# A change to a kernel

A Trainium2 kernel in raw Bass. Each change is traced through the code before it is run; then its result is given, and at the end why.

## The inputs

The reference program's inputs, by name, type and shape:

~~~text
x: float32 [6250, 256]
src: int32 [206250]
dst: int32 [206250]
L0_gnn_W: float32 [256, 256]
L0_gnn_attn_l: float32 [4, 64]
L0_gnn_attn_r: float32 [4, 64]
L0_gnn_bias: float32 [256]
L0_mix_Wq: float32 [256, 256]
L0_mix_bq: float32 [256]
L0_mix_Wk: float32 [256, 256]
L0_mix_bk: float32 [256]
L0_mix_Wv: float32 [256, 256]
L0_mix_bv: float32 [256]
L0_mix_Wo: float32 [256, 256]
L0_mix_bo: float32 [256]
L0_mix_W1: float32 [256, 1024]
L0_mix_b1: float32 [1024]
L0_mix_W2: float32 [1024, 256]
L0_mix_b2: float32 [256]
L0_mix_ln1_g: float32 [256]
L0_mix_ln1_b: float32 [256]
L0_mix_ln2_g: float32 [256]
L0_mix_ln2_b: float32 [256]
L0_ffn_router_w1: float32 [256, 128]
L0_ffn_router_b1: float32 [128]
L0_ffn_router_w2: float32 [128, 6]
L0_ffn_router_b2: float32 [6]
L0_ffn_expert_w1: float32 [6, 256, 256]
L0_ffn_expert_b1: float32 [6, 256]
L0_ffn_expert_w2: float32 [6, 256, 256]
L0_ffn_expert_b2: float32 [6, 256]
L0_ffn_expert_w3: float32 [6, 256, 256]
L0_ffn_expert_b3: float32 [6, 256]
~~~

## The kernel

This version passes the check below. Parts that the changes do not touch are left out, as marked.

~~~python
from contextlib import ExitStack
import concourse.bass as bass
from concourse import mybir
N, D, E, H, HD = 6250, 256, 206250, 4, 64
P = 125
NT = N // P
TE = 128
PAIR = 2
NP = -(-E // (TE * PAIR))
EPAD = NP * PAIR * TE
BATCH = 4
BODY = 4
SLOTS = BATCH * BODY
SB = BATCH // PAIR
ROUNDS = -(-(NP + NT) * PAIR // SLOTS)
CH = -(-(ROUNDS * SLOTS // PAIR + 4) // 128)
ROW = D + H
NCB = NT + 1
# ... lines 19 to 21 left out
NE = 6
MT = 2
NJ = NT // MT
# ... lines 25 to 33 left out
BATCHES = ROUNDS * BODY
DEPTH = 4
assert N == NT * P and NP == 2 * HALF and NT % AU == 0 and KV_ROUNDS + NT + DEPTH - 1 < ROUNDS and BODY == 4
class Chain:
    def __init__(self, engine, semaphore):
        self.engine, self.semaphore, self.base, self.n = engine, semaphore, 0, 0
    def start(self, base):
        self.base, self.n = base, 0
    def __call__(self, instruction):
        self.n += 1
        instruction.then_inc(self.semaphore, 1)
        self.engine.wait_ge(self.semaphore, self.base + self.n)
# ... lines 46 to 48 left out
def past(engine, semaphore, value):
    if not isinstance(value, int) or value > 0:
        engine.wait_ge(semaphore, value)
def gps_layer(nc, x, src, dst, gW, attn_l, attn_r, gbias, Wq, bq, Wk, bk, Wv, bv, Wo, bo, W1, b1, W2, b2,
# ... lines 53 to 58 left out
    ds = bass.ds
    feat_d = nc.dram_tensor("feat_d", (N, ROW), fp32, kind="Internal").ap()
# ... lines 61 to 67 left out
    ctx, raw, edge, tables, early, mixer, experts = [ExitStack() for _ in range(7)]
    with ctx:
        def sb(name, shape, dt=fp32, where=ctx):
            return where.enter_context(nc.sbuf_tensor(name, shape, dt))
        def sem(name):
            return ctx.enter_context(nc.semaphore(name))
        ident = sb("ident", [128, 128])
        ones = sb("ones", [128, 128])
        zero = sb("zero", [128, ROW])
# ... lines 77 to 81 left out
        rows = sb("rows", [128, 9, D])
        BK, BV, BO, B2, G1, E1, G2, E2, GB = range(9)
# ... lines 84 to 87 left out
        acc = sb("acc", [P, NCB * ROW])
# ... lines 89 to 105 left out
        blk = sb("blk", [1, CH * 128 + SB], i32, edge)
# ... lines 107 to 110 left out
        first = sb("first", [1, NP], i32, tables)
# ... lines 112 to 122 left out
        G = sb("G", [128, SLOTS, ROW], fp32, edge)
        idx = sb("idx", [128, SLOTS], i32, edge)
        S = sb("S", [128, BODY, BATCH, P], fp32, edge)
# ... lines 126 to 131 left out
        fe = sb("fe", [P, AU, ROW], fp32, early)
# ... lines 133 to 159 left out
        xh = [sb(f"x{n}h", [128, NE, 2, D], half, experts) for n in (1, 2, 3)]
        xl = [sb(f"x{n}l", [128, NE, 2, D], half, experts) for n in (1, 2, 3)]
        mb = sb("mb", [P, MT, D], fp32, experts)
        mx = sb("mx", [P, 2, MT, D], fp32, experts)
        mf = sb("mf", [P, MT, D], fp32, experts)
        me = sb("me", [P, MT, D], fp32, experts)
        mfT = sb("mfT", [128, 2, MT * P], fp32, experts)
        ms = sb("ms", [128, 2, 2, MT * P], half, experts)
# ... lines 168 to 174 stand in the diff
        s_turn = sem("s_turn")
        s_const = sem("s_const")
        s_vconst = sem("s_vconst")
        s_kload = sem("s_kload")
# ... lines 179 to 218 left out
        s_acc = sem("s_acc")
# ... lines 220 to 260 left out
        s_och = sem("s_och")
        s_rch = sem("s_rch")
        s_r2ch = sem("s_r2ch")
        s_mch = sem("s_mch")
# ... lines 265 to 270 stand in the diff
        m_mv = sem("m_mv")
        m_sd = sem("m_sd")
        m_f = sem("m_f")
        m_fT = sem("m_fT")
        m_fe = sem("m_fe")
# ... lines 276 to 282 left out
        m_wt = sem("m_wt")
        m_wT = sem("m_wT")
        m_we = sem("m_we")
        m_bb = sem("m_bb")
        m_c = sem("m_c")
        m_cl = sem("m_cl")
        m_s = sem("m_s")
# ... lines 290 to 296 left out
        m_oa = sem("m_oa")
        m_st = sem("m_st")
        m_ch = sem("m_ch")
        block = ctx.enter_context(nc.Block())
        def settle(engine):
            engine.sem_inc(s_turn, 1)
        @block.sync
        def _(sp):
            with nc.allow_non_contiguous_dma("first destination of each pair, biases by partition"):
                sp.dma_start(first[:, :], dst2[:, 0:1].rearrange("t e -> e t")).then_inc(s_first, 16)
# ... lines 307 to 311 left out
            def load_x(t, u):
                sp.dma_start(xin[:, u, :], x[ds(t * P, P), :]).then_inc(s_xin[u], 16)
# ... lines 314 to 319 left out
            sp.dma_start(blk[:, SB:], blk_d[:, :]).then_inc(s_blk, 16)
            def store_xn(i, u):
                t = i * AU + u
                sp.wait_ge(s_xn, t + 1)
                sp.dma_start(xn_d[ds(t * P, P), :], xn[:, u, :]).then_inc(s_xns[u], 16)
                sp.wait_ge(s_xs, t + 1)
                sp.dma_start(xx_d[ds(t * P, P), :], xs[:, u, :]).then_inc(s_xss[u], 16)
            with sp.Fori(0, NT // AU - 1) as i:
# ... lines 328 to 332 left out
            vectors = [(rows[:, n, :], v.partition_broadcast(128)) for n, v in
# ... lines 334 to 352 left out
            assert len(wl) + len(nl) == WLOADS and len(kl) == KLOADS
# ... lines 354 to 357 left out
            with nc.allow_non_contiguous_dma("biases by partition"):
# ... lines 359 to 365 left out
            with sp.Fori(0, KV_ROUNDS) as i:
                for u in range(2):
                    sp.wait_ge(s_kmm[u], i)
                    sp.dma_start(xm[:, u, :], xT_d[ds((i * 2 + u) * 128, 128), :]).then_inc(s_kx[u], 16)
            sp.wait_ge(s_kmm[0], KV_ROUNDS)
            def load_xm(m):
                past(sp, s_pq, m)
                sp.dma_start(xm[:, 0, :], xT_d[ds(m * 128, 128), :]).then_inc(s_xm, 16)
            def load_xr(m):
                past(sp, s_res, m)
                sp.dma_start(xr[:, :], xn_d[ds(m * P, P), :]).then_inc(s_xr, 16)
            def load_xo(m):
                past(sp, s_o, m)
                sp.dma_start(xo[:, :], xx_d[ds(m * P, P), :]).then_inc(s_xo, 16)
            def store_base(m):
                sp.wait_ge(s_o, m + 1)
                sp.dma_start(base_d[ds(m * P, P), :], ob[:, :]).then_inc(s_os, 16)
# ... lines 383 to 390 left out
            with sp.Fori(0, NT - 4) as i:
# ... lines 392 to 401 left out
            def load_base(j):
                sp.wait_ge(m_x, j)
                sp.dma_start(mb[:, :, :], base_d[ds(j * MT * P, MT * P), :].rearrange("(s p) n -> p s n", p=P)
                             ).then_inc(m_b, 16)
            def store_out(j):
                sp.wait_ge(m_oa, MT * NE * (j + 1))
                sp.dma_start(out[ds(j * MT * P, MT * P), :].rearrange("(s p) n -> p s n", p=P), mx[:, 1, :, :]
                             ).then_inc(m_st, 16)
            sp.wait_ge(s_acc, SB * (BATCHES + 1))
            load_base(0)
            load_base(1)
            with sp.Fori(0, NJ - 2) as j:
                store_out(j)
                load_base(j + 2)
            store_out(NJ - 2)
            store_out(NJ - 1)
            sp.wait_ge(m_st, 16 * NJ)
        @block.gpsimd
        def _(pool):
# ... lines 421 to 430 left out
            pool.memset(acc[:, :], 0.0).then_inc(s_const, 1)
# ... lines 432 to 440 left out
            with pool.Fori(0, NT // AU) as i:
                for u in range(AU):
                    pool.wait_ge(s_xn, i * AU + u + 1)
                    pool.wait_ge(s_xss[u], i * 16)
                    pool.tensor_tensor(xs[:, u, :], xin[:, u, :], xn[:, u, :], ALU.add).then_inc(s_xs, 1)
# ... lines 446 to 449 left out
            def gather(bt, k):
                pool.wait_ge(s_idx[bt], k + 1)
                settle(pool)
# ... lines 453 to 456 left out
            for bt in range(BODY):
                gather(bt, 0)
            with pool.Fori(0, ROUNDS - 1) as k:
# ... lines 460 to 465 stand in the diff
                act.wait_ge(s_mv, i + 1)
                act.activation(rstd[:, 0, :], mv[:, :, 1], ACT.Sqrt, bias=eps[0:P, :]).then_inc(s_sd, 1)
            def block_T(i, u):
                t = i * AU + u
                act.wait_ge(s_xt, t + 1)
                past(act, s_xts[u], i * 32)
                act.activation(xT[:, u, :], bank[4 + u % 2][:, 0:2 * P], ACT.Copy).then_inc(s_xte, 1)
                act.wait_ge(s_xte, t + 1)
                act.dma_start(xT_d[ds(t * 128, 128), :], xT[:, u, :]).then_inc(s_xts[u], 16)
            def features(i, u):
                t = i * AU + u
                act.wait_ge(s_f, t + 1)
                act.activation(nodes[:, ds(t, 1), :].rearrange("p t h -> p (t h)"),
                               bank[6 + u % 2][0:P, D:ROW + H], ACT.Copy)
                act.activation(fe[:, u, :], bank[6 + u % 2][0:P, 0:ROW], ACT.Copy).then_inc(s_fe, 1)
                act.wait_ge(s_fe, t + 1)
                act.dma_start(feat_d[ds(t * P, P), :], fe[:, u, :]).then_inc(s_xts[u], 16)
            def first_round(i, last):
                block_T(i, 0)
                for u in range(AU):
                    if u + 1 < AU:
                        block_T(i, u + 1)
                    elif not last:
# ... lines 489 to 492 left out
            with act.Fori(0, NT // AU - 1) as i:
                first_round(i, False)
            first_round(NT // AU - 1, True)
            def indices(bt, k):
                act.activation(idx[:, bt * BATCH:(bt + 1) * BATCH],
                               srct[:, ds(k * (SLOTS // PAIR) + bt * SB, SB), :].rearrange("p s u -> p (s u)"),
# ... lines 499 to 502 left out
            def edge_weights(n, bt):
                act.wait_ge(s_arg, n + 1)
                act.activation(G[:, bt * BATCH:(bt + 1) * BATCH, D:ROW], arg[:, 2, :, :], ACT.Exp
# ... lines 506 to 525 left out
            with act.Fori(0, KV_ROUNDS) as i:
# ... lines 527 to 534 left out
            def queries_in(m):
                act.wait_ge(s_pq, m + 1)
                past(act, s_pa, m)
# ... lines 538 to 544 left out
            def attention_T(m):
                act.wait_ge(s_pT, m + 1)
                past(act, s_po, m)
# ... lines 548 to 555 left out
            def norm_T(m):
                act.wait_ge(s_fy, m + 1)
                past(act, s_fh, m * 2)
                act.activation(yT[:, :, :].rearrange("p c n -> p (c n)"), bank[4][:, 0:2 * P], ACT.Copy
                               ).then_inc(s_yT, 1)
            def keep_norm(m):
                act.wait_ge(s_y, m + 1)
                past(act, s_r2, m)
                act.activation(y[:, 1, :], y[:, 0, :], ACT.Copy).then_inc(s_yc, 1)
            def hidden(m, half):
                act.wait_ge(s_fh, m * 2 + half + 1)
                past(act, s_fw if half else s_fa, m)
# ... lines 568 to 595 left out
            with act.Fori(DEPTH - 1, NT) as i:
# ... lines 597 to 599 left out
            with act.Fori(KV_ROUNDS + NT + DEPTH - 1, ROUNDS - 1) as k:
# ... lines 601 to 604 left out
            def elu_exp(j, s):
                act.wait_ge(m_em, j * MT + s + 1)
                act.activation(me[:, s, :], me[:, s, :], ACT.Exp).then_inc(m_ee, 1)
            def row_deviations(j):
                act.wait_ge(m_mv, j + 1)
                act.activation(mw[:, :, 1, 0:1], mw[:, :, 0, 1:2], ACT.Sqrt, bias=eps[0:P, :]).then_inc(m_sd, 1)
            def rows_T(j):
                act.wait_ge(m_fT, j + 1)
                past(act, m_cl, j)
                act.activation(mfT[:, :, :].rearrange("p c n -> p (c n)"), bank[0][:, 0:2 * MT * P],
                               ACT.Copy).then_inc(m_fe, 1)
# ... lines 616 to 618 left out
            def router_exps(j):
                act.wait_ge(m_lm, j + 1)
                act.activation(mw[:, :, 3, 0:NE], mw[:, :, 2, 0:NE], ACT.Exp).then_inc(m_le, 1)
            def top_exps(j):
                act.wait_ge(m_d, j + 1)
                act.activation(mw[:, :, 8, 0:1], mw[:, :, 7, 0:1], ACT.Exp).then_inc(m_de, 1)
            def weights_T(j):
                act.wait_ge(m_wT, j + 1)
                past(act, m_bb, j)
# ... lines 628 to 633 stand in the diff
                done, at_bank, bias, done_r, done_l = (
                    (m_h1, 3, eb1c, m_h1r, m_h1l), (m_h2, 4, eb2c, m_h2r, m_h2l))[layer]
                act.wait_ge(done, j * NE + e + 1)
                past(act, done_l, j * NE + e)
                for to in (hid[:, layer, :, :], hs[:, layer, e % 2, 0, :, :]):
                    for c in range(2):
                        last = act.activation(to[:, c, :], bank[at_bank][:, c * MT * P:(c + 1) * MT * P],
# ... lines 641 to 667 stand in the diff
            act.wait_ge(s_acc, SB * (BATCHES + 1))
            for e in range(2):
                weights_high(e)
            for s in range(MT):
                elu_exp(0, s)
            row_deviations(0)
# ... lines 674 to 685 stand in the diff
        def _(dve):
            dve.memset(ones[:, :], 1.0)
            dve.memset(zero[:, :], 0.0)
            dve.memset(eps[:, :], EPS)
            dve.memset(nodes[:, :, :], 0.0)
            dve.memset(blk[:, 0:SB], 0)
            dve.memset(kvbd[:, :, :], 0.0).then_inc(s_vconst, 1)
            tab = Chain(dve, s_tab)
            dve.wait_ge(s_gload, 48)
            for c in range(2):
                for a in range(2):
                    tab(dve.tensor_tensor(prod[:, a, :], wext[:, c, 0:D], lr[:, a, :], ALU.mult))
                    tab(dve.tensor_reduce(wext[:, c, D + a * H:D + (a + 1) * H],
                                          prod[:, a, :].rearrange("p (h d) -> p h d", h=H), AX, ALU.add))
            assert tab.n == WEXT_LINKS
            dve.wait_ge(s_first, 16)
            tab(dve.tensor_copy(pos[:, 0, :], first[:, :]))
            tab(dve.tensor_scalar(pos[:, 0, :], pos[:, 0, :], 0.5, 1.0 / P, ALU.add, ALU.mult))
            tab(dve.tensor_scalar(first[:, :], pos[:, 0, :], -0.5, None, ALU.add))
            dve.wait_ge(s_const, 5)
            dve.tensor_tensor(pos[:, 0, :], first[:, :], pos[:, 1, :], ALU.add).then_inc(s_pos, 1)
            dve.wait_ge(s_tpe, 1)
            for c in range(CH):
                for b in range(2):
                    tab(dve.tensor_scalar(below[:, :], bank[b][:, 0:HALF], step[:, c:c + 1], 0.0,
                                          ALU.is_le, ALU.add, accum_out=count[:, b, c:c + 1]))
            tab(dve.scalar_tensor_tensor(out=tpair[:, 0, :], in0=count[:, 0, :], scalar=-1.0, in1=count[:, 1, :],
                                         op0=ALU.add, op1=ALU.add))
# ... lines 714 to 716 left out
            tab(dve.tensor_scalar(tpair[:, 2, :], tpair[:, 1, :], float(P), None, ALU.mult))
            tab(dve.tensor_copy(tpi[:, 0, :], tpair[:, 0, :]))
            dve.tensor_copy(tpi[:, 1, :], tpair[:, 1, :]).then_inc(s_tix, 1)
            ch = Chain(dve, s_ach)
            with dve.Fori(0, NT // AU) as i:
# ... lines 722 to 726 left out
                settle(dve)
# ... lines 728 to 731 left out
                ch(dve.reciprocal(rstd[:, 1, :], rstd[:, 0, :]))
                for u in range(AU):
# ... lines 734 to 736 left out
                    dve.tensor_scalar(xn[:, u, :], xin[:, u, :], mv[:, u, 0:1], rstd[:, 1, u:u + 1],
                                      ALU.subtract, ALU.mult).then_inc(s_xn, 1)
# ... lines 739 to 751 left out
            nch = Chain(dve, s_nch)
# ... lines 753 to 757 left out
            dve.tensor_scalar(gmax[0:H, 8:8 + H], ident[0:H, 0:H], gmax[0:H, 5:6], None, ALU.mult).then_inc(s_gm, 1)
# ... lines 759 to 762 left out
            nch(dve.tensor_tensor(one[:, :, 0:H], nodes[:, :, H:2 * H],
                                  gmax[0:P, 12:16].unsqueeze(1).to_broadcast([P, NCB, H]), ALU.add))
            nch(dve.tensor_copy(nodes[:, :, 0:H], nodes[:, :, H:2 * H]))
            nch(dve.scalar_tensor_tensor(out=nodes[:, :, H:2 * H], in0=one[:, :, 0:H], scalar=0.2,
                                         in1=one[:, :, 0:H], op0=ALU.mult, op1=ALU.max))
# ... lines 768 to 778 left out
            def one_hots(n, ring):
                columns = dstt[:, ds(n * SB, SB), :].rearrange("p s u -> p (s u)")
                dve.tensor_tensor(S[:, ring, :, :], iota[:, :].unsqueeze(1).to_broadcast([128, BATCH, P]),
                                  columns.unsqueeze(2).to_broadcast([128, BATCH, P]), ALU.is_equal
                                  ).then_inc(s_S, 1)
            def packed(pair):
                return dve.value_load(pack[0:1, 0, ds(pair, 1)], min_val=0, max_val=PACK ** 4 - 1)
            def add_sums(n, blocks):
                for q, b in enumerate(blocks):
                    dve.wait_ge(s_sum, n * SB + q + 1)
                    if not isinstance(n, int) or n * SB + q > 0:
                        dve.wait_ge(s_acc, n * SB + q)
                    dve.tensor_tensor(acc[:, ds(b * ROW, ROW)], bank[2 + q][0:P, 0:ROW],
                                      acc[:, ds(b * ROW, ROW)], ALU.add).then_inc(s_acc, 1)
            zch = Chain(dve, s_zch)
            def exponents(n, bt, rounds):
# ... lines 795 to 799 left out
                zch(dve.tensor_tensor(arg[:, 0, :, :], slots[:, :, D:ROW], er[:, :, 0:H], ALU.add))
                zch(dve.scalar_tensor_tensor(out=arg[:, 1, :, :], in0=arg[:, 0, :, :], scalar=0.2,
                                             in1=arg[:, 0, :, :], op0=ALU.mult, op1=ALU.max))
                dve.tensor_tensor(arg[:, 2, :, :], arg[:, 1, :, :], er[:, :, H:2 * H], ALU.subtract
                                  ).then_inc(s_arg, 1)
            def messages(n, bt):
# ... lines 806 to 808 left out
                dve.tensor_tensor(features, features,
                                  slots[:, :, D:ROW].unsqueeze(3).to_broadcast([128, BATCH, H, HD]), ALU.mult
                                  ).then_inc(s_msg, 1)
            ahead = {}
            def edges(k, bt, last=False):
                n = k * BODY + bt
                if bt % 2 == 0:
                    ahead[0] = packed(k * 2 + bt // 2)
# ... lines 817 to 820 left out
                if not last or bt + 3 < BODY:
                    dve.wait_ge(s_sum, n * SB + SB)
# ... lines 823 to 844 left out
            def keys_in(i, u):
# ... lines 846 to 849 left out
                dve.tensor_tensor(vb[:, u, :, 0:128], bank[4][0:P, D:2 * D].rearrange("p (c n) -> p c n", c=2),
                                  rows[0:P, BV, :].rearrange("p (c n) -> p c n", c=2), ALU.add)
                kch(dve.tensor_tensor(kb[:, u, :], bank[4][0:P, 0:D], rows[0:P, BK, :], ALU.add))
                dve.tensor_scalar(ke[:, u, :], kb[:, u, :], 0.0, None, ALU.min).then_inc(s_km, 1)
            def keys_phi(i, u):
                dve.wait_ge(s_ke, i * 2 + u + 1)
                dve.scalar_tensor_tensor(out=kb[:, u, :], in0=kb[:, u, :], scalar=0.0, in1=ke[:, u, :],
                                         op0=ALU.max, op1=ALU.add).then_inc(s_kp, 1)
            with dve.Fori(0, KV_ROUNDS) as i:
# ... lines 859 to 875 left out
            mch = Chain(dve, s_mch)
# ... lines 877 to 879 left out
            def queries_phi(m):
                dve.wait_ge(s_qe, m + 1)
                dve.scalar_tensor_tensor(out=qb[:, :, :], in0=qb[:, :, :], scalar=0.0, in1=qe[:, :, :],
                                         op0=ALU.max, op1=ALU.add).then_inc(s_qp, 1)
            def attention(m):
                dve.wait_ge(s_pa, m + 1)
                past(dve, s_pT, m)
# ... lines 887 to 889 left out
                mch(dve.tensor_scalar(z.rearrange("p (c h) -> p c h", c=2), both[:, :, 128:128 + H], 1e-6, None,
                                      ALU.add))
                mch(dve.reciprocal(z, z))
                dve.tensor_tensor(at[:, :].rearrange("p (c h d) -> p c h d", c=2, h=H),
                                  both[:, :, 0:128].rearrange("p c (h d) -> p c h d", h=H),
                                  z.rearrange("p (c h) -> p c h", c=2).unsqueeze(3).to_broadcast([P, 2, H, MD]),
                                  ALU.mult).then_inc(s_at, 1)
            rch = [Chain(dve, s_rch), Chain(dve, s_r2ch)]
            def moments(k, m, bias, column, mean_var):
# ... lines 899 to 901 left out
                rch[k](dve.tensor_tensor(res[:, k, :], res[:, k, :], rows[0:P, bias, :], ALU.add))
                rch[k](dve.bn_stats(zs[:, 32 + 8 * k:38 + 8 * k], res[:, k, :]))
                settle(dve)
                dve.bn_aggr(zs[:, column:column + 2], zs[:, 32 + 8 * k:38 + 8 * k]).then_inc(mean_var, 1)
            nln = [Chain(dve, s_lch), Chain(dve, s_l2ch)]
            def reciprocals(i):
                dve.wait_ge(s_sdm, i)
                dve.reciprocal(zs[:, 22:24], zs[:, 20:22]).then_inc(s_rs, 1)
                dve.wait_ge(s_rs, i + 1)
            def norm(k, m, gain, shift, to):
                mean = 16 + 2 * k
                nln[k].start(m)
                nln[k](dve.scalar_tensor_tensor(out=res[:, k, :], in0=res[:, k, :], scalar=zs[:, mean:mean + 1],
                                                in1=rows[0:P, gain, :], op0=ALU.subtract, op1=ALU.mult))
                return dve.scalar_tensor_tensor(out=to, in0=res[:, k, :], scalar=zs[:, 22 + k:23 + k],
                                                in1=rows[0:P, shift, :], op0=ALU.mult, op1=ALU.add)
            def first_residual(m):
                dve.wait_ge(s_po, m + 1)
                dve.wait_ge(s_xr, (m + 1) * 16)
                dve.tensor_tensor(res[:, 0, :], bank[5][0:P, 0:D], xr[:, :], ALU.add).then_inc(s_res, 1)
                dve.wait_ge(s_res, m + 1)
                moments(0, m, BO, 16, s_mv1)
            def first_norm(m):
                past(dve, s_fy, m)
                past(dve, s_yc, m)
                norm(0, m, G1, E1, y[:, 0, :]).then_inc(s_y, 1)
            def second_residual(m):
                dve.wait_ge(s_fw, m + 1)
                dve.wait_ge(s_yc, m + 1)
                past(dve, s_o, m)
                dve.tensor_tensor(res[:, 1, :], bank[6][0:P, 0:D], y[:, 1, :], ALU.add).then_inc(s_r2, 1)
            och = Chain(dve, s_och)
            def result(m):
                past(dve, s_os, m * 16)
# ... lines 936 to 938 left out
                dve.tensor_tensor(ob[:, :], ob[:, :], xo[:, :], ALU.add).then_inc(s_o, 1)
# ... lines 940 to 965 left out
            with dve.Fori(DEPTH - 1, NT) as i:
# ... lines 967 to 969 left out
            with dve.Fori(KV_ROUNDS + NT + DEPTH - 1, ROUNDS - 1) as k:
                for bt in range(BODY):
                    edges(k, bt)
            for bt in range(BODY):
                edges(ROUNDS - 1, bt, last=True)
# ... lines 975 to 1003 stand in the diff
                for s in range(MT):
                    last = dve.bn_aggr(mw[:, s, 0, 0:2], mw[:, s, 10, 0:6])
                last.then_inc(m_mv, 1)
            def norm_rows(j):
                dve.wait_ge(m_sd, j + 1)
                mc(dve.reciprocal(mw[:, :, 1, 1:2], mw[:, :, 1, 0:1]))
                for s in range(MT):
                    last = dve.tensor_scalar(mf[:, s, :], mx[:, 0, s, :], mw[:, s, 0, 0:1], mw[:, s, 1, 1:2],
                                             ALU.subtract, ALU.mult)
                last.then_inc(m_f, 1)
            def logits_low(j):
                dve.wait_ge(m_l, j + 1)
                logits = bank[2][0:P, 0:MT * 8].rearrange("p (s n) -> p s n", s=MT)[:, :, 0:NE]
                mc(dve.tensor_tensor(mw[:, :, 2, 0:NE], logits,
                                     rb2r[0:P, :].unsqueeze(1).to_broadcast([P, MT, NE]), ALU.add))
                mc(dve.tensor_reduce(mw[:, :, 1, 2:3].rearrange("p s n -> p (s n)"), mw[:, :, 2, 0:NE], AX, ALU.max))
                dve.tensor_tensor(mw[:, :, 2, 0:NE], mw[:, :, 2, 0:NE],
                                  mw[:, :, 1, 2:3].to_broadcast([P, MT, NE]), ALU.subtract).then_inc(m_lm, 1)
            def top_two(j):
                dve.wait_ge(m_le, j + 1)
                mc(dve.tensor_reduce(mw[:, :, 1, 3:4].rearrange("p s n -> p (s n)"), mw[:, :, 3, 0:NE], AX, ALU.add))
                mc(dve.reciprocal(mw[:, :, 1, 4:5], mw[:, :, 1, 3:4]))
                mc(dve.tensor_tensor(mw[:, :, 3, 0:NE], mw[:, :, 3, 0:NE],
                                     mw[:, :, 1, 4:5].to_broadcast([P, MT, NE]), ALU.mult))
                for s in range(MT):
                    settle(dve)
                    mc(dve.max(mw[:, s, 4, :], mw[:, s, 3, :]))
                    settle(dve)
                    mc(dve.max_index(mi[:, s, :], mw[:, s, 4, :], mw[:, s, 3, :]))
                dve.tensor_tensor(mw[:, :, 7, 0:1], mw[:, :, 4, 1:2], mw[:, :, 4, 0:1], ALU.subtract
                                  ).then_inc(m_d, 1)
            def routing_weights(j):
                dve.wait_ge(m_de, j + 1)
                mc(dve.tensor_copy(mw[:, :, 5, :], mi[:, :, :]))
                mc(dve.tensor_scalar(mw[:, :, 8, 1:2], mw[:, :, 8, 0:1], 1.0, None, ALU.add))
                mc(dve.reciprocal(mw[:, :, 8, 2:3], mw[:, :, 8, 1:2]))
                mc(dve.tensor_tensor(mw[:, :, 8, 3:4], mw[:, :, 8, 0:1], mw[:, :, 8, 2:3], ALU.mult))
                for s in range(MT):
# ... lines 1042 to 1065 stand in the diff
                dve.tensor_tensor(ms[:, 1, :, :], mfT[:, :, :], ms[:, 0, :, :], ALU.subtract).then_inc(m_cl, 1)
            def hidden_low(j, e, layer):
                dve.wait_ge((m_h1r, m_h2r)[layer], j * NE + e + 1)
                dve.tensor_tensor(hs[:, layer, e % 2, 1, :, :], hid[:, layer, :, :], hs[:, layer, e % 2, 0, :, :],
                                  ALU.subtract).then_inc((m_h1l, m_h2l)[layer], 1)
            def weights_low(e):
                for layer, w in enumerate((x1, x2, x3)):
# ... lines 1073 to 1125 stand in the diff
            pe.wait_ge(s_const, 5)
            pe.wait_ge(s_pos, 1)
            for b in range(2):
                last = pe.matmul(bank[b][:, 0:HALF], ones[0:1, :], pos[:, 0, b * HALF:(b + 1) * HALF],
# ... lines 1130 to 1140 left out
            with pe.Fori(0, NT // AU) as i:
                block_T(i, 0)
                for u in range(AU):
# ... lines 1144 to 1148 left out
                    for c in range(2):
                        last = pe.matmul(bank[6 + u % 2][0:P, 0:ROW + H], xT[:, u, c * P:(c + 1) * P], wext[:, c, :],
# ... lines 1151 to 1172 left out
            def packed(pair):
                return pe.value_load(pack[0:1, 1, ds(pair, 1)], min_val=0, max_val=PACK ** 4 - 1)
            def logits(n, par, blocks):
                pe.wait_ge(s_ste, n + 1)
                for q, b in enumerate(blocks):
                    for j in range(q * PAIR, (q + 1) * PAIR):
                        for part in range(3):
                            last = pe.matmul(bank[1][:, j * 2 * H:(j + 1) * 2 * H],
                                             ST[0:P, par, j * TE:(j + 1) * TE],
                                             nodep[:, part, ds(b * (2 * H), 2 * H)],
                                             start=(part == 0), stop=(part == 2))
                last.then_inc(s_er, 1)
            ahead = {}
            def edges(k, bt, last=False, beside=()):
                n = k * BODY + bt
                if not last or bt + 1 < BODY:
# ... lines 1189 to 1191 left out
                    else:
                        now = ahead[0]
                    logits(n + 1, (bt + 1) % 2, [unpack(now, (bt + 1) % 2 * SB + q) for q in range(SB)])
# ... lines 1195 to 1199 left out
                if bt == 0 or (bt == 2 and not last):
                    ahead[0] = packed(k * 2 + bt // 2 + 1)
                pe.wait_ge(s_msg, n + 1)
                for q in range(SB):
                    pe.wait_ge(s_acc, n * SB + q + 1)
                    for u in range(PAIR):
                        j = q * PAIR + u
                        done = pe.matmul(bank[2 + q][0:P, 0:ROW], S[:, bt, j, :], G[:, bt * BATCH + j, :],
# ... lines 1208 to 1214 left out
            logits(0, 0, [unpack(blocks_0, q) for q in range(SB)])
            pe.wait_ge(s_ste, 1)
            transposes(1, 1)
            for q in range(SB):
                pe.matmul(bank[2 + q][0:P, 0:ROW], zero[:, 0:P], zero[:, :], start=True, stop=True
# ... lines 1220 to 1236 left out
            with pe.Fori(0, KV_ROUNDS) as i:
# ... lines 1238 to 1244 left out
            def queries(m):
                pe.wait_ge(s_xm, (m + 1) * 16)
                past(pe, s_h, m * 2 - 4)
# ... lines 1248 to 1252 left out
            def attend(m):
                pe.wait_ge(s_qp, m + 1)
                past(pe, s_res, m)
# ... lines 1256 to 1259 left out
            def attention_T(m):
                pe.wait_ge(s_at, m + 1)
                past(pe, s_yT, m)
# ... lines 1263 to 1277 left out
            def hidden(m, half, newest):
                pe.wait_ge(s_yT, m + 1)
                if half == 0:
                    past(pe, s_r2, m)
                elif newest is not None:
# ... lines 1283 to 1318 left out
            with pe.Fori(DEPTH - 1, NT) as i:
# ... lines 1320 to 1322 left out
            with pe.Fori(KV_ROUNDS + NT + DEPTH - 1, ROUNDS - 1) as k:
                for bt in range(BODY):
                    edges(k, bt)
            for bt in range(BODY):
# ... lines 1327 to 1333 stand in the diff
                                            mf[:, s, c * 128:(c + 1) * 128], ident[0:P, 0:P])
                last.then_inc(m_fT, 1)
            def router_1(j):
                pe.wait_ge(m_fe, j + 1)
                for c in range(2):
                    last = pe.matmul(bank[1][:, 0:MT * P], r1[:, c, :], mfT[:, c, :], start=(c == 0), stop=(c == 1))
# ... lines 1340 to 1346 stand in the diff
                last.then_inc(m_l, 1)
# ... lines 1348 to 1359 stand in the diff
            def hidden_layer(out_bank, w, e, parts, low, low_count, done):
                pe.wait_ge(low, low_count)
                products = [(p, part, c) for p, part in ((xh[w], 0), (xl[w], 0), (xh[w], 1)) for c in range(2)]
                for o in range(2):
# ... lines 1364 to 1368 left out
            def layer_1(j, e):
                pe.wait_ge(m_c, j + 1)
                past(pe, m_h1r, j * NE + e)
                hidden_layer(3, 0, e, ms, m_cl, j + 1, m_h1)
            def layer_2(j, e):
                pe.wait_ge(m_h1r, j * NE + e + 1)
                past(pe, m_h2r, j * NE + e)
                hidden_layer(4, 1, e, hs[:, 0, e % 2, :, :, :], m_h1l, j * NE + e + 1, m_h2)
            def layer_3(j, e):
                pe.wait_ge(m_h2r, j * NE + e + 1)
                pe.wait_ge(m_h2l, j * NE + e + 1)
                for s in range(MT):
                    if e >= 1:
                        pe.wait_ge(m_oa, (j * NE + e - 1) * MT + s + 1)
                    else:
                        past(pe, m_oa, j * (NE * MT))
                    products = [(w, part, c) for w, part in ((xh[2], 0), (xl[2], 0), (xh[2], 1)) for c in range(2)]
                    for n, (w, part, c) in enumerate(products):
# ... lines 1387 to 1422 stand in the diff
        'L0_ffn_router_w1', 'L0_ffn_router_b1', 'L0_ffn_router_w2', 'L0_ffn_router_b2', 'L0_ffn_expert_w1',
        'L0_ffn_expert_b1', 'L0_ffn_expert_w2', 'L0_ffn_expert_b2', 'L0_ffn_expert_w3', 'L0_ffn_expert_b3']
def kernel(**inputs):
# ... lines 1426 to 1442 left out
~~~

## The check

Each version is built for the chip and then run in the instruction-level simulator with its race detector on. The run must end, and the outputs must be finite and agree with the reference within bounds. A version can fail by a data race, a semaphore race, a deadlock, NaN or inf, wrong values, a read of memory that it has not written, or a refusal by the build. The simulator fills memory that was never written with NaN and refuses most reads of bytes that still belong to an earlier tile.

## Change 1, to the kernel above

~~~diff
--- before.py
+++ after.py
@@ -168,7 +168,7 @@
         mrh = sb("mrh", [128, MT * P], fp32, experts)
         mw = sb("mw", [P, MT, 16, 8], fp32, experts)
         mi = sb("mi", [P, MT, 8], u32, experts)
-        wt = sb("wt", [P, 2, MT, NE], fp32, experts)
+        wt = sb("wt", [P, MT, NE], fp32, experts)
         wtT = sb("wtT", [NE, MT, P], fp32, experts)
         experts.close()
         bank = [ctx.enter_context(nc.psum_tensor(f"bank{i}", [128, 512], fp32)) for i in range(8)]
@@ -265,6 +265,8 @@
         m_xh = sem("m_xh")
         m_xl = sem("m_xl")
         m_b = sem("m_b")
+        m_rc = sem("m_rc")
+        m_pch = sem("m_pch")
         m_em = sem("m_em")
         m_ee = sem("m_ee")
         m_x = sem("m_x")
@@ -460,6 +462,39 @@
                 for bt in range(BODY):
                     pool.wait_ge(s_sum, SB * (k * BODY + bt + 2))
                     gather(bt, k + 1)
+            pc = Chain(pool, m_pch)
+            def graph_rows(j):
+                pc.start(j * 4 * MT)
+                past(pool, m_fT, j)
+                for s in range(MT):
+                    sums = acc[:, ds((j * MT + s) * ROW, ROW)]
+                    pc(pool.tensor_tensor(mf[:, s, :].rearrange("p (h d) -> p h d", h=H),
+                                          sums[:, 0:D].rearrange("p (h d) -> p h d", h=H),
+                                          sums[:, D:ROW].unsqueeze(2).to_broadcast([P, H, HD]), ALU.mult))
+                for s in range(MT):
+                    pc(pool.tensor_tensor(mf[:, s, :], mf[:, s, :], rows[0:P, GB, :], ALU.add))
+                for s in range(MT):
+                    settle(pool)
+                    pool.tensor_scalar(me[:, s, :], mf[:, s, :], 0.0, None, ALU.min).then_inc(m_em, 1)
+            def rows_before_experts(j):
+                for s in range(MT):
+                    settle(pool)
+                    pc(pool.tensor_scalar(mf[:, s, :], mf[:, s, :], 0.0, -1.0, ALU.max, ALU.add))
+                for s in range(MT):
+                    pool.wait_ge(m_ee, j * MT + s + 1)
+                    pc(pool.tensor_tensor(mf[:, s, :], mf[:, s, :], me[:, s, :], ALU.add))
+                pool.wait_ge(m_b, (j + 1) * 16)
+                past(pool, m_oa, (j - 1) * (NE * MT) + MT)
+                for s in range(MT):
+                    last = pool.tensor_tensor(mx[:, 0, s, :], mf[:, s, :], mb[:, s, :], ALU.add)
+                last.then_inc(m_x, 1)
+            pool.wait_ge(m_rc, 1)
+            for j in range(2):
+                graph_rows(j)
+                rows_before_experts(j)
+            with pool.Fori(2, NJ) as j:
+                graph_rows(j)
+                rows_before_experts(j)
         @block.scalar
         def _(act):
             def deviations(i):
@@ -628,6 +663,7 @@
                 act.activation(wtT[:, :, :], bank[2][0:NE, 128:128 + MT * P].rearrange("p (s n) -> p s n", s=MT),
                                ACT.Copy).then_inc(m_we, 1)
             def place(j):
+                act.wait_ge(m_fe, j + 1)
                 past(act, m_h1, j * NE)
                 act.activation(ms[:, 0, :, :], mfT[:, :, :], ACT.Copy).then_inc(m_c, 1)
             def relus(j, e, layer):
@@ -641,27 +677,31 @@
                                               ACT.Relu, bias=bias[:, e, c:c + 1])
                 last.then_inc(done_r, 1)
             def tile_of_experts(j, ahead):
-                relus(j, 0, 0)
                 for e in range(NE):
                     if e + 1 < NE:
                         relus(j, e + 1, 0)
+                    elif ahead:
+                        relus(j + 1, 0, 0)
+                    if ahead:
+                        if e == 3:
+                            rows_T(j + 1)
+                        if e == 4:
+                            place(j + 1)
                     relus(j, e, 1)
-                    if ahead:
-                        if e == 0:
+                    if e == 0:
+                        top_exps(j)
+                        if ahead:
                             for s in range(MT):
                                 elu_exp(j + 1, s)
-                        if e == 1:
+                    if e == 2:
+                        weights_T(j)
+                        if ahead:
                             row_deviations(j + 1)
-                        if e == 2:
-                            rows_T(j + 1)
+                    if ahead:
                         if e == 3:
                             router_hidden(j + 1)
-                        if e == 4:
+                        if e == 5:
                             router_exps(j + 1)
-                        if e == 5:
-                            top_exps(j + 1)
-                            place(j + 1)
-                            weights_T(j + 1)
             def weights_high(e):
                 for layer, w in enumerate((x1, x2, x3)):
                     act.activation(xh[layer][:, e, :, :], w[:, e, :, :], ACT.Copy).then_inc(m_xh, 1)
@@ -674,12 +714,12 @@
             for e in range(2, NE):
                 weights_high(e)
             rows_T(0)
+            place(0)
             router_hidden(0)
             router_exps(0)
-            top_exps(0)
-            place(0)
-            weights_T(0)
-            with act.Fori(0, NJ - 1) as j:
+            relus(0, 0, 0)
+            tile_of_experts(0, True)
+            with act.Fori(1, NJ - 1) as j:
                 tile_of_experts(j, True)
             tile_of_experts(NJ - 1, False)
         @block.vector
@@ -975,29 +1015,8 @@
             rest = packed(BATCHES // 2)
             add_sums(BATCHES, [unpack(rest, q) for q in range(SB)])
             mc = Chain(dve, m_ch)
-            def graph_rows(j, s):
-                b = j * MT + s
-                sums = acc[:, ds(b * ROW, ROW)]
-                mc(dve.tensor_scalar(mw[:, s, 9, 0:H], sums[:, D:ROW], 1e-37, None, ALU.max))
-                mc(dve.reciprocal(mw[:, s, 9, 0:H], mw[:, s, 9, 0:H]))
-                mc(dve.tensor_tensor(mf[:, s, :].rearrange("p (h d) -> p h d", h=H),
-                                     sums[:, 0:D].rearrange("p (h d) -> p h d", h=H),
-                                     mw[:, s, 9, 0:H].unsqueeze(2).to_broadcast([P, H, HD]), ALU.mult))
-                mc(dve.tensor_tensor(mf[:, s, :], mf[:, s, :], rows[0:P, GB, :], ALU.add))
-                dve.tensor_scalar(me[:, s, :], mf[:, s, :], 0.0, None, ALU.min).then_inc(m_em, 1)
-            def base_rows(j):
-                dve.wait_ge(m_b, (j + 1) * 16)
-                for s in range(MT):
-                    dve.wait_ge(m_ee, j * MT + s + 1)
-                    mc(dve.scalar_tensor_tensor(out=mf[:, s, :], in0=mf[:, s, :], scalar=0.0, in1=me[:, s, :],
-                                                op0=ALU.max, op1=ALU.add))
-                    last = dve.scalar_tensor_tensor(out=mx[:, 0, s, :], in0=mf[:, s, :], scalar=-1.0,
-                                                    in1=mb[:, s, :], op0=ALU.add, op1=ALU.add)
-                    if s == MT - 1:
-                        last.then_inc(m_x, 1)
-                        dve.wait_ge(m_x, j + 1)
-                    else:
-                        mc(last)
+            def row_moments(j):
+                dve.wait_ge(m_x, j + 1)
                 for s in range(MT):
                     mc(dve.bn_stats(mw[:, s, 10, 0:6], mx[:, 0, s, :]))
                 settle(dve)
@@ -1042,24 +1061,25 @@
                     for r in range(2):
                         mc(dve.tensor_scalar(mw[:, s, 11 + r, 0:NE], iota[0:P, 0:NE], mw[:, s, 5, r:r + 1],
                                              mw[:, s, 8, 2 + r:3 + r], ALU.is_equal, ALU.mult))
-                dve.wait_ge(m_s, j)
-                dve.tensor_tensor(wt[:, 0, :, :], mw[:, :, 11, 0:NE], mw[:, :, 12, 0:NE], ALU.add).then_inc(m_wt, 1)
+                past(dve, m_wT, j)
+                dve.tensor_tensor(wt[:, :, :], mw[:, :, 11, 0:NE], mw[:, :, 12, 0:NE], ALU.add).then_inc(m_wt, 1)
                 dve.wait_ge(m_wt, j + 1)
-            def start_tile(j):
+            def add_biases(j):
                 dve.wait_ge(m_bb, j + 1)
-                dve.wait_ge(m_st, j * 16)
-                dve.tensor_copy(wt[:, 1, :, :], wt[:, 0, :, :])
+                dve.wait_ge(m_oa, (j * NE + 3) * MT)
                 dve.tensor_tensor(mx[:, 1, :, :].rearrange("p s n -> p (s n)"),
-                                  mx[:, 0, :, :].rearrange("p s n -> p (s n)"), bank[7][0:P, 0:MT * D], ALU.add
+                                  mx[:, 1, :, :].rearrange("p s n -> p (s n)"), bank[7][0:P, 0:MT * D], ALU.add
                                   ).then_inc(m_s, 1)
                 dve.wait_ge(m_s, j + 1)
             def add_expert(j, e):
+                if e == 0:
+                    past(dve, m_st, j * 16)
                 for s in range(MT):
                     dve.wait_ge(m_o, (j * NE + e) * MT + s + 1)
                     if e >= 1:
                         dve.wait_ge(m_oa, (j * NE + e - 1) * MT + s + 1)
                     dve.scalar_tensor_tensor(out=mx[:, 1, s, :], in0=bank[5 + s][0:P, 0:D],
-                                             scalar=wt[:, 1, s, e:e + 1], in1=mx[:, 1, s, :],
+                                             scalar=wt[:, s, e:e + 1], in1=mx[:, 1 if e else 0, s, :],
                                              op0=ALU.mult, op1=ALU.add).then_inc(m_oa, 1)
             def rows_low(j):
                 dve.wait_ge(m_c, j + 1)
@@ -1073,53 +1093,55 @@
                     dve.wait_ge(m_xh, e * 3 + layer + 1)
                     dve.tensor_tensor(xl[layer][:, e, :, :], w[:, e, :, :], xh[layer][:, e, :, :], ALU.subtract
                                       ).then_inc(m_xl, 1)
-            def tile_of_experts(j, ahead):
-                hidden_low(j, 0, 0)
-                start_tile(j)
+            def tile_of_experts(j, ahead, first=False):
                 for e in range(NE):
                     if e + 1 < NE:
                         hidden_low(j, e + 1, 0)
+                    elif ahead:
+                        hidden_low(j + 1, 0, 0)
+                    if ahead and e == 4:
+                        rows_low(j + 1)
+                    hidden_low(j, e, 1)
+                    if e == 0:
+                        top_two(j)
+                        if not first:
+                            add_expert(j - 1, NE - 1)
+                    if e == 1:
+                        routing_weights(j)
+                    if e == 4:
+                        add_biases(j)
                     if ahead:
-                        if e == 0:
-                            graph_rows(j + 1, 0)
+                        if e == 2:
+                            row_moments(j + 1)
                         if e == 5:
-                            top_two(j + 1)
-                    hidden_low(j, e, 1)
-                    if ahead:
-                        if e == 0:
-                            for s in range(1, MT):
-                                graph_rows(j + 1, s)
-                        if e == 1:
-                            base_rows(j + 1)
-                        if e == 2:
-                            norm_rows(j + 1)
-                        if e == 4:
                             logits_low(j + 1)
-                        if e == 5:
-                            routing_weights(j + 1)
-                            rows_low(j + 1)
                     if e >= 1:
                         add_expert(j, e - 1)
-                add_expert(j, NE - 1)
+                    if ahead and e == 2:
+                        norm_rows(j + 1)
+            dve.wait_ge(s_acc, SB * (BATCHES + 1))
+            sums_of_weights = acc[:, :].rearrange("p (t n) -> p t n", n=ROW)[:, 0:NT, D:ROW]
+            mc(dve.tensor_scalar(sums_of_weights, sums_of_weights, 1e-37, None, ALU.max))
+            dve.reciprocal(sums_of_weights, sums_of_weights).then_inc(m_rc, 1)
             mc(dve.memset(mw[:, :, 3, :], -1.0))
-            for s in range(MT):
-                graph_rows(0, s)
             for e in range(2):
                 weights_low(e)
-            base_rows(0)
+            row_moments(0)
             norm_rows(0)
             for e in range(2, NE):
                 weights_low(e)
+            rows_low(0)
             logits_low(0)
-            top_two(0)
-            routing_weights(0)
-            rows_low(0)
-            pro = mc.n
-            with dve.Fori(0, NJ - 1) as j:
-                mc.start(pro + j * (pro - 1))
+            hidden_low(0, 0, 0)
+            before = mc.n
+            tile_of_experts(0, True, first=True)
+            links = mc.n - before
+            with dve.Fori(1, NJ - 1) as j:
+                mc.start(before + j * links)
                 tile_of_experts(j, True)
-                assert mc.n == pro - 1, (mc.n, pro)
+            mc.start(before + (NJ - 1) * links)
             tile_of_experts(NJ - 1, False)
+            add_expert(NJ - 1, NE - 1)
         @block.tensor
         def _(pe):
             pe.wait_ge(s_vconst, 1)
@@ -1327,7 +1349,7 @@
                 edges(ROUNDS - 1, bt, last=True)
             def rows_T(j):
                 pe.wait_ge(m_f, j + 1)
-                pe.wait_ge(m_fe, j)
+                past(pe, m_c, j)
                 for s in range(MT):
                     for c in range(2):
                         last = pe.transpose(bank[0][:, c * MT * P + s * P:c * MT * P + (s + 1) * P],
@@ -1340,7 +1362,7 @@
                 last.then_inc(m_r, 1)
             def router_2(j):
                 pe.wait_ge(m_rr, j + 1)
-                pe.wait_ge(m_we, j)
+                past(pe, m_we, j)
                 for s in range(MT):
                     last = pe.matmul(bank[2][0:P, s * 8:s * 8 + NE], mrh[:, s * P:(s + 1) * P], r2[:, :],
                                      start=True, stop=True)
@@ -1348,12 +1370,12 @@
             def weights_T(j):
                 pe.wait_ge(m_wt, j + 1)
                 for s in range(MT):
-                    last = pe.transpose(bank[2][0:NE, 128 + s * P:128 + (s + 1) * P], wt[:, 0, s, :],
+                    last = pe.transpose(bank[2][0:NE, 128 + s * P:128 + (s + 1) * P], wt[:, s, :],
                                         ident[0:P, 0:P])
                 last.then_inc(m_wT, 1)
             def biases(j):
                 pe.wait_ge(m_we, j + 1)
-                pe.wait_ge(m_s, j)
+                past(pe, m_s, j)
                 for s in range(MT):
                     last = pe.matmul(bank[7][0:P, s * D:(s + 1) * D], wtT[:, s, :], e3b[:, :], start=True, stop=True)
                 last.then_inc(m_bb, 1)
@@ -1387,36 +1409,39 @@
                         last = pe.matmul(bank[5 + s][0:P, 0:D], hs[:, 1, e % 2, part, c, s * P:(s + 1) * P],
                                          w[:, e, c, :], start=(n == 0), stop=(n == len(products) - 1))
                     last.then_inc(m_o, 1)
-            def tile_of_experts(j, ahead):
-                layer_1(j, 0)
+            def tile_of_experts(j, ahead, first=False):
                 for e in range(NE):
                     if e + 1 < NE:
                         layer_1(j, e + 1)
+                    elif ahead:
+                        layer_1(j + 1, 0)
+                    if ahead and e == 3:
+                        rows_T(j + 1)
                     layer_2(j, e)
+                    if e == 3:
+                        biases(j)
                     if e >= 1:
                         layer_3(j, e - 1)
+                    elif not first:
+                        layer_3(j - 1, NE - 1)
+                    if e == 2:
+                        weights_T(j)
                     if ahead:
-                        if e == 2:
-                            rows_T(j + 1)
                         if e == 3:
                             router_1(j + 1)
                         if e == 4:
                             router_2(j + 1)
-                        if e == 5:
-                            weights_T(j + 1)
-                layer_3(j, NE - 1)
-                if ahead:
-                    biases(j + 1)
             pe.wait_ge(s_os, 16 * NT)
             rows_T(0)
             router_1(0)
             router_2(0)
-            weights_T(0)
-            biases(0)
             pe.wait_ge(m_xl, 3 * NE)
-            with pe.Fori(0, NJ - 1) as j:
+            layer_1(0, 0)
+            tile_of_experts(0, True, first=True)
+            with pe.Fori(1, NJ - 1) as j:
                 tile_of_experts(j, True)
             tile_of_experts(NJ - 1, False)
+            layer_3(NJ - 1, NE - 1)
 _INS = ['x', 'src', 'dst', 'L0_gnn_W', 'L0_gnn_attn_l', 'L0_gnn_attn_r', 'L0_gnn_bias', 'L0_mix_Wq', 'L0_mix_bq',
         'L0_mix_Wk', 'L0_mix_bk', 'L0_mix_Wv', 'L0_mix_bv', 'L0_mix_Wo', 'L0_mix_bo', 'L0_mix_W1', 'L0_mix_b1',
         'L0_mix_W2', 'L0_mix_b2', 'L0_mix_ln1_g', 'L0_mix_ln1_b', 'L0_mix_ln2_g', 'L0_mix_ln2_b',
~~~

### Trace

1. The hunks, in order.
- `wt` drops from `[P, 2, MT, NE]` to `[P, MT, NE]`.
- New semaphores `m_rc` and `m_pch`.
- GpSimd gains `graph_rows` and `rows_before_experts` (acc, rows, mf, me, mx[:,0], mb; m_em, m_x).
- ACT `place` waits on m_fe. The ACT tile order and prologue change.
- DVE loses `graph_rows`/`base_rows` and gains `row_moments`. `wt` is guarded by m_wT. `start_tile` becomes `add_biases` at e == 4. Expert 0 reads mx[:,0]. Expert 5 moves into the next tile.
- The DVE prologue puts reciprocals into acc and bumps m_rc.
- PE: `rows_T` waits on m_c. `weights_T`, `biases` and `layer_3(…, NE-1)` move.

2. Pool chain count. `pc.start(j * 4 * MT)` steps by 8. Per tile the chained calls are 2 multiplies, 2 bias adds, 2 max/add and 2 exp adds, which makes 8. Tile 0 ends at 8, tile 1 starts at 8, tile 24 starts at 192. The counts agree.

3. Pool operands. Everything is in SBUF: acc, rows, mf, me, mb, mx. There is no PSUM operand, which the Trainium skill's GPSIMD reference would forbid. That page also warns that consecutive Pool instructions do not synchronise the cores. Every read here is of the same partitions that the same core wrote, and every dependent read follows a `pc` wait. The `me` read of mf, followed by the in-place mf write, is write-after-read on the same partitions of the same core.

4. Are acc and rows ready for Pool? DVE waits on `s_acc, SB * (BATCHES + 1)`, chains the max, and increments m_rc on the reciprocal. Pool waits on `m_rc, 1`. The reciprocal covers columns D:ROW of blocks 0..NT-1, exactly what b = 0..49 read. A zero sum gives about 1e37 times 0, which is finite. The GB row was read by DVE before, and m_rc follows DVE's earlier waits. The load's own wait line is left out.

5. mf reuse. Pool tile j writes mf after `past(pool, m_fT, j)`, so PE's transposes of tile j-1 are complete, and with them norm_rows(j-1). norm_rows(j) writes mf after m_sd, which follows m_mv and m_x, whose increment comes after Pool's last mf read. Closed.

6. mx[:,0] reuse. Its readers are row_moments (chained), norm_rows (covered by m_fT) and add_expert(j-1, 0). The guard is `past(pool, m_oa, (j - 1) * (NE * MT) + MT)`. j = 0 gives -10, skipped; j = 1 gives 2; j = 2 gives 14. add_expert(0,0) brings m_oa to 2 and add_expert(1,0) brings it to 14. The values match.

7. Does the base load deadlock? load_base(2) follows store_out(0), which needs m_oa 12. That comes from add_expert(0,5), in DVE tile 1 at e = 0. Pool tile 2 then needs m_b 48 and m_oa 14; the latter comes at e = 1. row_moments(2) stands at e = 2 of tile 1, after both. For tile 1, load_base(1) needs only m_x 1.

8. The look-ahead chain within tile j.
- e = 0: Pool rows j+1 need m_fT j+1, set one tile earlier. ACT elu_exp serves them.
- e = 2: DVE row_moments, ACT row_deviations after weights_T(j), DVE norm_rows. ACT weights_T(j) needs PE weights_T(j), which stands behind layer_3(j,1). That needs expert 0 added (DVE e = 1) and m_wt (DVE e = 1). routing_weights needs ACT top_exps at e = 0, fed by top_two at e = 0.
- e = 3: PE rows_T, ACT rows_T, PE router_1, ACT router_hidden.
- e = 4: ACT place, DVE rows_low, PE router_2.
- e = 5: PE layer_1(j+1,0), DVE logits_low, ACT router_exps.
Each wait points to an earlier position or to a line that does not depend back. No cycle is found.

9. Prologue. PE router_1(0) and router_2(0) need ACT rows_T and router_hidden, in that order; place stands between those two on ACT. DVE rows_low(0) needs place(0), which stands ahead of router_exps(0). ACT router_exps(0) needs logits_low(0), which needs m_l from router_2(0), before PE's wait for m_xl 18. DVE issues all weights_low first. layer_1(0,0) then has m_c 1 and m_cl 1. This finishes.

10. ms and mfT. place(j+1) waits on m_h1 ≥ 6(j+1), so layer_1(j,5) is finished. rows_low(j+1) follows by m_c. layer_1(j+1,0) waits on m_c and m_cl of j+2. ACT rows_T(j+1) overwrites mfT after m_cl j+1; router_1(j) precedes that m_fT on PE, where matmuls complete in program order. Bank 0 is protected by m_c ≥ j, since place waits on m_fe first.

11. hid and hs across tiles. relus(j+1,0,0) writes hs[0, parity 0], last read by layer_2(j,4). ACT waited on that m_h2 in relus(j,4,1). Its hid write needs m_h1l 6(j+1), from hidden_low(j,5,0) at DVE e = 4. relus(j,1,1) writes hs[1, parity 1], read by layer_3(j-1,5); PE runs that after layer_2(j,0) and before layer_2(j,1), whose m_h2 is awaited.

12. Single wt. It is written at DVE e = 1 of tile j. add_expert(j-1,5) is at e = 0 before it, on the same in-order queue, with chained waits between. PE's read is guarded by m_wT ≥ j. Expert 0 is added after `dve.wait_ge(m_wt, j + 1)`. Closed.

13. mx[:,1] and the biases. add_expert(j,0) waits on m_st ≥ 16j, then overwrites. At e = 4 experts 0..2 are in, so m_oa = 12j + 6, and the guard `(j * NE + 3) * MT` is the same number. Expert 3 follows the m_s wait. Each tile adds its bias once, and all six experts once; the last one comes from the trailing `add_expert(NJ - 1, NE - 1)`.

14. PSUM banks 2, 5, 6 and 7. Could bank 2 collide? weights_T(j) follows logits_low(j) by m_wt. router_2(j+1) waits on m_we ≥ j+1, so ACT has finished reading, and DVE's logits read comes after m_l. Bank 7 is rewritten only after m_s ≥ j. Banks 5 and 6 wait on m_oa 12j for e = 0, which add_expert(j-1,5) gives.

15. The DVE chain. `links` is measured on tile 0, and `first` removes only add_expert, which has no mc call. The starts before + j·links match, the final tile included. mw rows: top_two(j) finishes with row 3 before logits_low(j+1) sets m_lm, so router_exps cannot overtake it.

16. Aliased expert memory. Pool's first writes to mf and me follow m_rc, thus everything DVE knew when it wrote them before. mx also waits on m_b and m_ee, as DVE did. The address layout is partly left out. The two additional semaphores count against the 256 on the core, of which some are reserved, though the total cannot be formed.

17. Forecast: no fault appears in the printed lines. The riskiest new access is Pool's write of mx[:,0] beside DVE's expert sums, closed by `past(pool, m_oa, (j - 1) * (NE * MT) + MT)`. What remains is doubt about left-out lines and GpSimd build rules. The version should pass.

Verdict before the run: it passes the check (chance of passing: 83 in 100).

### Result

The version passed the check.

## Why change 1 passed

A near version failed with a data race:

~~~text
RaceCondition: Single-core race (core 0)
READ(mfT) without proper synchronization with prior op WRITE(mfT) which is Activation instruction #2369, but this READ is only synchronized with Activation instructions through #2356.
Prior Instruction I-1593 : ACT Activation wait:S[m_fT]>=1 out=[dt.float32@mfT_set:[[500, 128], [1, 500]]] in=[dt.float32@bank0_set:[[512, 128], [1, 500]], 0, 1, 0] func=ActivationFunctionType.Copy  update:S[m_fe]++1
Current Instruction I-1594 : ACT Activation out=[dt.float32r@ms_set:[[1000, 128], [1, 500]]] in=[dt.float32@mfT_set:[[500, 128], [1, 500]], 0, 1, 0] func=ActivationFunctionType.Copy  update:S[m_c]++1
~~~

From that version to this one:

~~~diff
--- before.py
+++ after.py
@@ -664,4 +664,5 @@
                                ACT.Copy).then_inc(m_we, 1)
             def place(j):
+                act.wait_ge(m_fe, j + 1)
                 past(act, m_h1, j * NE)
                 act.activation(ms[:, 0, :, :], mfT[:, :, :], ACT.Copy).then_inc(m_c, 1)
~~~

The easiest place to break is the new ScalarE prologue, where `rows_T(0)` is followed at once by `place(0)`. `rows_T` writes `mfT` and increments `m_fe`; `place` reads `mfT` into `ms[:, 0, :, :]`. At j = 0, `past(act, m_h1, j * NE)` emits nothing, so only `act.wait_ge(m_fe, j + 1)` stands between the write and the read.

The near version lacks exactly that line. Its message names the pair: I-1593 writes `mfT` after `m_fT >= 1`, and I-1594 reads it with no wait. By the message, the read was synchronized only through Activation #2356, while the writer is #2369.

The deciding rule is the message's: program order on ScalarE does not complete a write for the next read. The Trainium skill's Vector engine page measures the like for a ScalarE accumulator output used as the next op's `scale`. It does not measure this copy pair.

The removed prologue had `router_hidden(0)`, `router_exps(0)` and `top_exps(0)` between the two. PE's `router_1` waits on `m_fe`, so `router_exps` reached that completion through `m_l` and `m_lm`. In the looped order, `router_hidden(j + 1)` still stands between `rows_T` and `place`. It likely gives the same protection, but its body is left out.

On a chip. No chip run of this version is shown, and a pass in the simulator leaves that open.

The trace in hindsight. The forecast was right, but its reasons only partly meet the real risk. Step 10 came nearest, with "place waits on m_fe first". It used that wait to protect bank 0 and did not name the adjacent ScalarE write and read of `mfT`. Step 9 listed `rows_T`, `place` and `router_hidden` in order and checked only for progress. Step 17 ranked `mx[:,0]` as riskiest; the near run shows the sharper edge at `mfT`.

Steps 4 and 16 rested partly on left-out lines (the load of the GB row, the address layout). The pass settles these, and the GpSimd build doubt, for the build and simulator only.

To carry over. When a change moves a consumer directly behind its producer on one ScalarE queue, check that a wait or an explicit drain still covers the producer's completion, especially at trip 0 where `past` emits nothing; the calls formerly between them may have carried that wait.
